# Gated windowed and latent attention followed by hash-routed two-expert feed-forward

A Trainium2 kernel in raw Bass, and a series of changes to it. Each change is traced through the code, then its result is given.

The first phase loops over T tiles of 128 tokens in a software pipeline. The tensor engine writes local scores to `bS[0]` and `bS[1]` and latent scores to `bS[2]`, with masks added by matmul. The vector engine subtracts row maxima into `Pr`, the scalar engine applies the exponential, and `turn` and `weigh` transpose the result and multiply it by the values into `bV`. Normalising, gating, output projection, residual and layer norm follow, and the rows are scattered into `seg` by a hash of the token; the second phase runs `Fori` loops over expert tiles, each applying two neighbouring experts. All ordering between engines is by explicit semaphores, many of whose counts are computed from t, j and k.

## The inputs

The reference program's inputs, by name, type and shape:

~~~text
L0_attn_x: float32 [4, 512, 128]
L0_attn_wq: float32 [128, 128]
L0_attn_wk: float32 [128, 128]
L0_attn_wv: float32 [128, 128]
L0_attn_wgq: float32 [128, 64]
L0_attn_wgk: float32 [128, 64]
L0_attn_wgv: float32 [128, 64]
L0_attn_r_out_w: float32 [64, 128]
L0_attn_gate_local_w: float32 [16, 8]
L0_attn_gate_remote_w: float32 [16, 8]
L0_attn_w_out: float32 [128, 128]
L0_ffn_W1: float32 [8, 128, 512]
L0_ffn_b1: float32 [8, 512]
L0_ffn_W2: float32 [8, 512, 128]
L0_ffn_b2: float32 [8, 128]
~~~

## The kernel

This version passes the check below. Parts that the changes do not touch are left out, as marked.

~~~python
from contextlib import ExitStack
import concourse.bass as bass
from concourse import mybir
ALU = mybir.AluOpType
ACT = mybir.ActivationFunctionType
AX = mybir.AxisListType
F32 = mybir.dt.float32
BF16 = mybir.dt.bfloat16
I32 = mybir.dt.int32
U32 = mybir.dt.uint32
P = 128
NEG = -1.0e30
ROUND = 12582912.0
def bass_windowed_latent_attention_hash_moe(
    nc, x, wq, wk, wv, wgq, wgk, wgv, r_out_w, gate_l, gate_r, w_out, W1, b1, W2, b2, out, seg,
):
    NB, S, D = x.shape
    H, HD = gate_l.shape
    LD = wgq.shape[1]
    LH = LD // HD
    W = 32
    NL = 64
    CH = S // NL
    E, _, F = W1.shape
    FC = F // P
    KT_ = S // P
    T = NB * KT_
    BLK = P // W
    HP = H // 2
    LP = LH // 2
    PW = 2 * HD + 2
    SCALE = float(HD) ** -0.5
    EPS = 1e-5
    SEG = seg.shape[0] // E
    BA = FC // 2
    RING = 4
    XW = D + 1
    with ExitStack() as ctx:
        def sb(name, shape, dt=F32):
            return ctx.enter_context(nc.sbuf_tensor(name, shape, dt))
        def bank(name, dt=F32):
            return ctx.enter_context(nc.psum_tensor(name, [P, 512], dt))
        def sem(name):
            return ctx.enter_context(nc.semaphore(name))
# ... lines 45 to 49 left out
        gcol = sb("gcol", [P, 2])
        ident = sb("ident", [P, P])
        warm = sb("warm", [1, 1])
        half = sb("half", [P, 2])
        blk16 = sb("blk16", [P, H])
        slot4 = sb("slot4", [P, 4])
        gmat = sb("gmat", [P, 2 * H])
        sel_l = sb("sel_l", [P, P], BF16)
        neg_l = sb("neg_l", [P, 2, 2 * W], BF16)
        sel_r = sb("sel_r", [P, P], BF16)
        neg_r = sb("neg_r", [P, KT_, NL], BF16)
        xT = sb("xT", [P, 2, W + S])
        KT = sb("KT", [P, 2, S])
        QT = sb("QT", [P, 2, S])
        Kx = sb("Kx", [P, 2, 4, W + S])
        xp = sb("xp", [P, 2, NL])
        GQT = sb("GQT", [P, 2, S])
        GKs = sb("GKs", [P, 2, NL])
        GKx = sb("GKx", [P, 2, LH, NL])
        GVx = sb("GVx", [P, 2, LP, PW])
        gex = sb("gex", [P, 2, KT_, 2 * H])
        gat = sb("gat", [P, 2, KT_, 2 * H])
        Vx = sb("Vx", [P, 2, BLK, HP, PW])
        Pr = sb("Pr", [P, 2, 3, 512])
        PTs = sb("PTs", [P, 3, 4, P])
        mx = sb("mx", [P, 3, 8])
        rs = sb("rs", [P, 2, HP + LP, 2])
        grs = sb("grs", [P, 2, H])
        loc = sb("loc", [P, 2, D])
        rem = sb("rem", [P, 2, P])
        remT = sb("remT", [P, P])
        att0 = sb("att0", [P, D])
# ... lines 82 to 104 left out
        Z = E
# ... lines 106 to 137 left out
        ident_ok = sem("ident_ok")
        heads_ok = sem("heads_ok")
        masks_ok = sem("masks_ok")
        vconst_ok = sem("vconst_ok")
        pj_ready = sem("pj_ready")
        pj_free = sem("pj_free")
        kx_done = sem("kx_done")
        gk_done = sem("gk_done")
        xp_done = sem("xp_done")
        gat_done = sem("gat_done")
        scores = sem("scores")
        half_done = sem("half_done")
        shifted = sem("shifted")
        exped = sem("exped")
        turned = sem("turned")
        turned_out = sem("turned_out")
        pv_done = sem("pv_done")
        normed = sem("normed")
        remT_up = sem("remT_up")
        remT_out = sem("remT_out")
# ... lines 158 to 199 left out
        def others(t):
            b, k = divmod(t, KT_)
            u = []
            if b + 1 < NB:
                u += {0: [("xT", b + 1), ("K", b + 1)], 1: [("Q", b + 1), ("GQ", b + 1)], 2: [("G", b + 1)], 3: []}[k]
            if k == 0 and 2 <= b <= NB:
                u.append(("R", b - 2))
            if t == T + 2:
                u.append(("R", NB - 1))
            if t == 2:
                u.append(("B", 0))
            return u
# ... lines 212 to 219 left out
        def load_table(eng, tab, entries, ready, most):
            eng.wait_ge(ready, 1)
            return [eng.value_load(tab[0:1, i:i + 1], min_val=0, max_val=most) for i in entries]
        def expand(eng, dst, src, mask, n):
            return eng.tensor_tensor(
                dst, src.unsqueeze(1).to_broadcast([src.shape[0], n, src.shape[1]]),
                mask.unsqueeze(2).to_broadcast([src.shape[0], n, src.shape[1]]), ALU.mult)
        def ahead(eng, *sems, by=1):
            for s in sems:
                eng.sem_inc(s, by)
        @block.sync
        def _(sp):
            xr = x.rearrange("b (k p) d -> b p k d", p=P)
            def load_x(b):
                sp.dma_start(x_tok[:, b * KT_:(b + 1) * KT_, :], xr[b]).then_inc(x_in[b], 16)
# ... lines 235 to 246 left out
            sp.dma_start(seg.rearrange("(e s) w -> s e w", e=E)[0:P, :, :],
                         padrows[:].unsqueeze(1).to_broadcast([P, E, XW])).then_inc(padded, 16)
            for b in range(NB):
                sp.wait_ge(x_in[b], 16)
# ... lines 251 to 257 left out
            def load(row, k):
                sp.dma_start(xs[:], seg[bass.ds(row, P), :]).then_inc(tile_in, 16)
                sp.dma_start(xk[:, bass.ds((k % RING) * XW, XW)], seg[bass.ds(row, P), :]).then_inc(kept, 16)
# ... lines 261 to 274 left out
        def _(pool):
            count = [0]
            def link(ins):
                count[0] += 1
                ins.then_inc(pool_step, 1)
                pool.wait_ge(pool_step, count[0])
            def keep(v, base, pattern, mult, fill=0.0):
                link(nc.gpsimd.affine_select(out=v, in_=v, compare_op=ALU.is_ge, fill=fill, base=base,
                                             pattern=pattern, channel_multiplier=mult))
            link(nc.gpsimd.memset(ident[:], 0.0))
            nc.gpsimd.affine_select(out=ident[:], in_=ident[:], compare_op=ALU.not_equal, fill=1.0, base=0,
                                    pattern=[[-1, P]], channel_multiplier=1).then_inc(ident_ok, 1)
            nc.gpsimd.memset(half[:, 0:1], -0.5)
            nc.gpsimd.memset(half[:, 1:2], EPS)
            link(nc.gpsimd.memset(blk16[:], 1.0))
            keep(blk16[:], 0, [[-HD, H]], 1)
            keep(blk16[:], HD - 1, [[HD, H]], -1)
            link(nc.gpsimd.tensor_tensor(slot4[:], blk16[:, 0:4], blk16[:, 4:8], ALU.add))
            link(nc.gpsimd.tensor_tensor(slot4[:], slot4[:], blk16[:, 8:12], ALU.add))
            nc.gpsimd.tensor_tensor(slot4[:], slot4[:], blk16[:, 12:16], ALU.add).then_inc(heads_ok, 1)
            nc.gpsimd.memset(sel_l[:], 0.0)
            link(nc.gpsimd.memset(neg_l[:], 0.0))
            link(nc.gpsimd.memset(neg_l[W:2 * W, 1, 0:W], NEG))
            v = sel_l[0:W, :].rearrange("r (n q) -> r n q", q=W)
            link(nc.gpsimd.affine_select(out=v, in_=v, compare_op=ALU.not_equal, fill=1.0, base=0,
                                         pattern=[[0, BLK], [-1, W]], channel_multiplier=1))
            v = sel_l[W:2 * W, 0:W]
            link(nc.gpsimd.affine_select(out=v, in_=v, compare_op=ALU.not_equal, fill=1.0, base=0,
                                         pattern=[[-1, W]], channel_multiplier=1))
            keep(neg_l[0:W, :, :], -1, [[0, 2], [1, 2 * W]], -1, NEG)
            nc.gpsimd.affine_select(out=neg_l[0:W, :, :], in_=neg_l[0:W, :, :], compare_op=ALU.is_ge, fill=NEG, base=W,
                                    pattern=[[0, 2], [-1, 2 * W]], channel_multiplier=1).then_inc(masks_ok, 1)
            def latent_masks():
                nc.gpsimd.memset(neg_r[:], 0.0)
                link(nc.gpsimd.memset(sel_r[:], 0.0))
                link(nc.gpsimd.memset(sel_r[0:P // CH, :], 1.0))
                keep(sel_r[0:P // CH, :], 0, [[1, P]], -CH)
                keep(sel_r[0:P // CH, :], CH - 1, [[-1, P]], CH)
                nc.gpsimd.affine_select(
                    out=neg_r[0:P // CH, :, :], in_=neg_r[0:P // CH, :, :], compare_op=ALU.is_ge, fill=NEG, base=0,
                    pattern=[[P // CH, KT_], [-1, NL]], channel_multiplier=1).then_inc(masks_ok, 1)
            def routing_constants():
                nc.gpsimd.memset(ones[:], 1.0)
                link(nc.gpsimd.memset(before[:], 1.0))
                keep(before[:], -1, [[1, P]], -1)
                link(nc.gpsimd.memset(padrows[:], 0.0))
                nc.gpsimd.iota(padrows[:, D:XW].bitcast(I32), pattern=[[0, 1]], base=T * P,
                               channel_multiplier=0).then_inc(pad_ok, 1)
                link(nc.gpsimd.iota(eint[:, 0:E], pattern=[[SEG, E]], base=P, channel_multiplier=0))
                link(nc.gpsimd.iota(eint[:, E:], pattern=[[1, E]], base=-3 * E, channel_multiplier=0))
                link(nc.gpsimd.tensor_copy(efl[:], eint[:]))
                link(nc.gpsimd.tensor_copy(nextrow[:], efl[:, 0:E]))
                link(nc.gpsimd.iota(x1[:, :, D].bitcast(I32), pattern=[[P, T]], base=0, channel_multiplier=1))
            def gate_columns():
                pool.wait_ge(g_in, 32)
                for q in range(2):
                    nc.gpsimd.tensor_scalar(gmat[:, q * H:(q + 1) * H], blk16[:], gcol[:, q:q + 1], None,
                                            ALU.mult).then_inc(gmat_ok, 1)
            def expand_k(b):
                pool.wait_ge(pj_free, pj[("K", b)] + 1)
                expand(nc.gpsimd, Kx[:, b % 2, :, W:], KT[:, b % 2, :], slot4[:], 4).then_inc(kx_done, 1)
            def expand_gk(b):
                pool.wait_ge(pj_free, pj[("G", b)] + 1)
                expand(nc.gpsimd, GKx[:, b % 2, :, :], GKs[:, b % 2, :], blk16[:, 0:LH], LH).then_inc(gk_done, 1)
            def layernorm(t):
                q = t % 2
                pool.wait_ge(stats, t + 1)
                link(nc.gpsimd.tensor_scalar(rstd[:, q, :], mv[:, q, 1:2], EPS, None, ALU.add))
                ins = nc.gpsimd.tensor_tensor(rstd[:, q, :], rstd[:, q, :], half[:, 0:1], ALU.pow)
                if t == T - 1:
                    ins.then_inc(rstd_ok, 1)
                    return
                link(ins)
                nc.gpsimd.tensor_scalar(x1[:, t, 0:D], y[:, q, :], mv[:, q, 0:1], rstd[:, q, :],
                                        ALU.subtract, ALU.mult).then_inc(ln_done, 1)
            def scatter(c):
                pool.wait_ge(placed, c + 1)
                if c == 0:
                    pool.wait_ge(padded, 16)
                for t in chunks[c]:
                    pool.wait_ge(ln_done, t + 1)
                    nc.gpsimd.indirect_dma_start(seg, bass.IndirectOffsetOnAxis(ap=pos[:, t:t + 1], axis=0),
                                                 x1[:, t, :], None).then_inc(scattered, 16)
            latent_masks()
            gate_columns()
            expand_gk(0)
            routing_constants()
            for t in range(T + 3):
                b, k = divmod(t, KT_)
                if t >= 3:
                    layernorm(t - 3)
                if b + 1 < NB and k == 0:
                    expand_k(b + 1)
                if b + 1 < NB and k == 2:
                    expand_gk(b + 1)
                if t == 1:
                    pool.wait_ge(b2_in, 16)
                    nc.gpsimd.tensor_tensor(b2s[:, 0:E - 1, :], b2r[:, 0:E - 1, :], b2r[:, 1:E, :],
                                            ALU.add).then_inc(b2_ok, 1)
                    nc.gpsimd.tensor_tensor(b2s[:, E - 1, :], b2r[:, E - 1, :], b2r[:, 0, :], ALU.add).then_inc(b2_ok, 1)
                if k == 0 and 2 <= b <= NB:
                    scatter(b - 2)
            scatter(NB - 1)
# ... lines 378 to 380 left out
            def store(rows):
                nc.gpsimd.indirect_dma_start(
                    out.rearrange("b s d -> (b s) d"), bass.IndirectOffsetOnAxis(ap=idx[:], axis=0), rows, None,
                    bounds_check=T * P - 1, oob_is_err=False).then_inc(out_in, 16)
            link(nc.gpsimd.tensor_copy(idx[:], padrows[:, D:XW].bitcast(U32)))
            store(padrows[:, 0:D])
            pool.wait_ge(out_in, 16)
            store(padrows[:, 0:D])
            for e in range(E):
                with pool.Fori(first[e], first[e + 1]) as k:
                    pool.wait_ge(bn2, k + 1)
                    nc.gpsimd.tensor_tensor(rstd2[:], mv2[:, 1:2], half[:, 1:2], ALU.add).then_inc(rs1, 1)
                    pool.wait_ge(rs1, k + 1 + RING)
                    nc.gpsimd.tensor_tensor(rstd2[:], rstd2[:], half[:, 0:1], ALU.pow).then_inc(rs2, 1)
                    pool.wait_ge(out_in, k * 16 + 32)
                    nc.gpsimd.tensor_copy(idx[:], xk[:, bass.ds((k % RING) * XW + D, 1)].bitcast(U32)).then_inc(idx_ok, 1)
                    pool.wait_ge(table_ok, 1)
                    pool.wait_ge(idx_ok, k + 1 + RING)
                    pool.wait_ge(yo_ok, k + 1 + RING)
                    store(yo[:])
            pool.wait_ge(table_ok, 1)
            pool.wait_ge(out_in, first[E] * 16 + 32)
        @block.scalar
        def _(act):
            act.dma_start(wk_s[:], wk).then_inc(wk_in, 16)
            act.dma_start(wq_s[:], wq).then_inc(wq_in, 16)
            def take(use):
                kind, n = use
                act.wait_ge(pj_ready, pj[use] + 1)
                q = n % 2
                src = early_bank.get(use, bJ)
# ... lines 412 to 421 left out
                elif kind == "R":
                    if n >= 1:
                        act.wait_ge(placed, n)
                    m = (len(chunks[n]) + 1) * E
                    i = nc.scalar.copy(ranks[:].rearrange("p k e -> p (k e)")[:, 0:m], bJ[:, 0:m])
                elif kind == "V":
                    if n >= 2:
                        act.wait_ge(pv_done, 3 * (n - 1))
                    for c in range(2):
                        h = slice(64 * c, 64 * c + 64)
                        i = nc.scalar.copy(Vx[h, q, :, :, c * HD:(c + 1) * HD],
                                           bJ[h, 0:BLK * D // 2].rearrange("p (n a d) -> p n a d", n=BLK, d=HD))
                else:
# ... lines 435 to 439 left out
                                      1.0 / CH)
                    i = nc.scalar.activation(gex[:, q, :, :],
                                             src[:, P:P + KT_ * 2 * H].rearrange("p (k g) -> p k g", k=KT_),
                                             ACT.Exp, scale=-1.0)
                i.then_inc(pj_free, 1)
            def exp(t, j):
                act.wait_ge(shifted, 3 * t + j + 1)
                v = Pr[:, t % 2, j, :]
                nc.scalar.activation(v, v, ACT.Exp, scale=SCALE).then_inc(exped, 1)
            def turned_copy(t, j):
                u = 3 * t + j
                act.wait_ge(turned, u + 1)
                if t >= 1:
                    act.wait_ge(pv_done, u - 2)
                nc.scalar.copy(PTs[:, j, :, :], bT[u % 2][:].rearrange("p (c q) -> p c q", c=4)).then_inc(turned_out, 1)
            act.wait_ge(ident_ok, 1)
            nc.scalar.activation(warm[:], ident[0:1, 0:1], ACT.Exp)
            act.wait_ge(vconst_ok, 1)
            for use in first_uses:
                take(use)
            for t in range(T + 3):
# ... lines 461 to 463 left out
                if t >= 3:
                    act.wait_ge(attT_up, t - 2)
                    nc.scalar.copy(attT[:], aT).then_inc(attT_out, 1)
                if t < T:
# ... lines 468 to 475 left out
                if 2 <= t < T + 2:
                    act.wait_ge(remT_up, t - 1)
                    nc.scalar.copy(remT[:], rT).then_inc(remT_out, 1)
                for use in others(t):
# ... lines 480 to 485 left out
            for e in range(E):
                a = (e + 1) % E
                with act.Fori(first[e], first[e + 1]) as k:
                    act.wait_ge(up_a, k + 1)
                    act.wait_ge(down, k + 1)
                    for c in range(FC):
                        nc.scalar.activation(ha[:, c, :], bA[:, c * P:(c + 1) * P], ACT.Relu,
                                             bias=b1c[:, e * FC + c:e * FC + c + 1]).then_inc(relu_a, 1)
                    act.wait_ge(up_b, k + 2)
                    for c in range(BA):
                        nc.scalar.activation(hb[:, c, :], bB[:, c * P:(c + 1) * P], ACT.Relu,
                                             bias=b1c[:, a * FC + c:a * FC + c + 1]).then_inc(relu_a, 1)
        @block.vector
        def _(dve):
            count = [0]
            def link(ins):
                count[0] += 1
                ins.then_inc(dve_step, 1)
                dve.wait_ge(dve_step, count[0])
# ... lines 505 to 510 left out
            for c in range(2):
                h = slice(64 * c, 64 * c + 64)
                nc.vector.memset(Vx[h, :, :, :, 2 * HD + c:2 * HD + c + 1], 1.0)
                last = nc.vector.memset(GVx[h, :, :, 2 * HD + c:2 * HD + c + 1], 1.0)
            last.then_inc(vconst_ok, 1)
            def pooled(b):
                dve.wait_ge(pj_free, pj[("xT", b)] + 1)
                nc.vector.tensor_reduce(xp[:, b % 2, :], xT[:, b % 2, W:].rearrange("p (n c) -> p n c", c=CH),
                                        AX.X, ALU.add).then_inc(xp_done, 1)
            def gates(b):
                dve.wait_ge(pj_free, pj[("G", b)] + 1)
                g = gat[:, b % 2, :, :]
                link(nc.vector.tensor_scalar(g, gex[:, b % 2, :, :], 1.0, None, ALU.add))
                link(nc.vector.reciprocal(g, g))
            def shift(t, j):
                u = 3 * t + j
                dve.wait_ge(scores, u + 1)
                s = bS[j][:].rearrange("p (h k) -> p h k", h=8)
                link(nc.vector.tensor_reduce(mx[:, j, :], s, AX.X, ALU.max))
                if t >= 2:
                    dve.wait_ge(turned, u - 5)
                nc.vector.tensor_tensor(Pr[:, t % 2, j, :].rearrange("p (h k) -> p h k", h=8), s,
                                        mx[:, j, :].unsqueeze(2).to_broadcast([P, 8, 2 * W]),
                                        ALU.subtract).then_inc(shifted, 1)
            def normalise(t):
                q, b, k = t % 2, t // KT_, t % KT_
                dve.wait_ge(pv_done, 3 * t + 3)
                pv = bV[:, 0:(HP + LP) * PW].rearrange("p (a c) -> p a c", c=PW)
                link(nc.vector.reciprocal(rs[:, q, :, :], pv[:, :, 2 * HD:]))
                link(nc.vector.tensor_tensor(grs[:, q, :], rs[:, q, 0:HP, :].rearrange("p a c -> p (a c)"),
                                             gat[:, b % 2, k, 0:H], ALU.mult))
                nc.vector.tensor_tensor(
                    loc[:, q, :].rearrange("p (a c d) -> p a c d", c=2, d=HD),
                    pv[:, 0:HP, 0:2 * HD].rearrange("p a (c d) -> p a c d", c=2),
                    grs[:, q, :].rearrange("p (a c) -> p a c", c=2).unsqueeze(3).to_broadcast([P, HP, 2, HD]), ALU.mult)
                nc.vector.tensor_tensor(
                    rem[:, q, 0:LD].rearrange("p (a c d) -> p a c d", c=2, d=HD),
                    pv[:, HP:, 0:2 * HD].rearrange("p a (c d) -> p a c d", c=2),
                    rs[:, q, HP:, :].unsqueeze(3).to_broadcast([P, LP, 2, HD]), ALU.mult).then_inc(normed, 1)
            def gate(t):
                q, b, k = t % 2, t // KT_, t % KT_
                dve.wait_ge(rem_up, t + 1)
                if t >= 1:
                    dve.wait_ge(attT_up, t)
                link(nc.vector.tensor_tensor(
                    att0[:].rearrange("p (h d) -> p h d", d=HD), rM.rearrange("p (h d) -> p h d", d=HD),
                    gat[:, b % 2, k, H:].unsqueeze(2).to_broadcast([P, H, HD]), ALU.mult))
                nc.vector.tensor_tensor(att[:], att0[:], loc[:, q, :], ALU.add).then_inc(gated, 1)
            def residual(t):
                q = t % 2
                dve.wait_ge(proj_up, t + 1)
                if t >= 2:
                    dve.wait_ge(ln_done, t - 1)
                ins = nc.vector.tensor_tensor(y[:, q, :], wO, x_tok[:, t, :], ALU.add)
                ins.then_inc(summed, 1)
                dve.wait_ge(summed, t + 1)
                link(nc.vector.bn_stats(st[:, q, :], y[:, q, :]))
                nc.vector.bn_aggr(mv[:, q, :], st[:, q, :]).then_inc(stats, 1)
            def mark_rounded(c):
                m = len(chunks[c])
                dve.wait_ge(ln_done, chunks[c].stop)
                v = x1[:, chunks[c].start:chunks[c].stop, :]
                link(nc.vector.tensor_tensor(tsum[:, 0:m], v[:, :, 0], v[:, :, 1], ALU.add))
                link(nc.vector.tensor_scalar(near[:, 0:m], tsum[:, 0:m], ROUND, -ROUND, ALU.add, ALU.add))
                link(nc.vector.tensor_tensor(off[:, 0:m], near[:, 0:m], tsum[:, 0:m], ALU.subtract))
            def mark_truncated(c):
                m = len(chunks[c])
                nc.vector.tensor_scalar(over[:, 0:m], off[:, 0:m], 0.0, None, ALU.is_gt)
                link(nc.vector.tensor_scalar(frac[:, 0:m], off[:, 0:m], 0.0, None, ALU.not_equal))
                link(nc.vector.tensor_tensor(near[:, 0:m], near[:, 0:m], over[:, 0:m], ALU.subtract))
                link(nc.vector.scalar_tensor_tensor(frac[:, 0:m], tsum[:, 0:m], 0.0, frac[:, 0:m], ALU.is_lt, ALU.mult))
                link(nc.vector.tensor_tensor(near[:, 0:m], near[:, 0:m], frac[:, 0:m], ALU.add))
            def mark_group(c):
                m = len(chunks[c])
                link(nc.vector.tensor_scalar(off[:, 0:m], near[:, 0:m], 1.0 / E, 3.0 - 0.5 + 0.5 / E, ALU.mult, ALU.add))
                link(nc.vector.tensor_scalar(off[:, 0:m], off[:, 0:m], ROUND, -ROUND, ALU.add, ALU.add))
                link(nc.vector.scalar_tensor_tensor(near[:, 0:m], off[:, 0:m], -float(E), near[:, 0:m],
                                                    ALU.mult, ALU.add))
                nc.vector.tensor_tensor(onehot[:, 0:m, :], near[:, 0:m].unsqueeze(2).to_broadcast([P, m, E]),
                                        efl[:, E:].unsqueeze(1).to_broadcast([P, m, E]),
                                        ALU.is_equal).then_inc(marked, 1)
            def mark(c):
                mark_rounded(c)
                mark_truncated(c)
                mark_group(c)
            def place(c):
                m = len(chunks[c])
                dve.wait_ge(marked, c + 1)
                dve.wait_ge(pj_free, pj[("R", c)] + 1)
                link(nc.vector.tensor_tensor(cand[:, 0:m, :], ranks[:, 0:m, :],
                                             nextrow[:].unsqueeze(1).to_broadcast([P, m, E]), ALU.add))
                link(nc.vector.tensor_tensor(cand[:, 0:m, :], cand[:, 0:m, :], onehot[:, 0:m, :], ALU.mult))
                link(nc.vector.tensor_reduce(posf[:, 0:m], cand[:, 0:m, :], AX.X, ALU.add))
                link(nc.vector.tensor_tensor(nextrow[:], nextrow[:], ranks[:, m, :], ALU.add))
                nc.vector.tensor_copy(pos[:, chunks[c].start:chunks[c].stop], posf[:, 0:m]).then_inc(placed, 1)
# ... lines 606 to 618 left out
            pooled(0)
            dve.wait_ge(pj_free, pj[("K", 0)] + 1)
            dve.wait_ge(heads_ok, 1)
            for o in (slice(0, P), slice(P, S)):
                expand(nc.vector, Kx[:, 0, :, W + o.start:W + o.stop], KT[:, 0, o], slot4[:], 4).then_inc(kx_done, 1)
            for t in range(T + 3):
                b, k = divmod(t, KT_)
                if 2 <= t < T + 2:
                    normalise(t - 2)
                if t < T:
                    shift(t, 0)
                    if k == 1 and b + 1 < NB:
                        pooled(b + 1)
                    if k == 3 and 1 <= b < NB:
                        mark_rounded(b - 1)
                    shift(t, 1)
                    if k == 3 and 1 <= b < NB:
                        mark_truncated(b - 1)
                    if k == 0:
                        gates(b)
                if k == 0 and 2 <= b <= NB:
                    mark_group(b - 2)
                if t >= 3:
                    residual(t - 3)
                if t < T:
                    shift(t, 2)
                if 2 <= t < T + 2:
                    gate(t - 2)
                if t == T + 1:
                    mark(NB - 1)
                if k == 0 and 2 <= b <= NB:
                    place(b - 2)
            place(NB - 1)
            dve.wait_ge(rstd_ok, 1)
            q = (T - 1) % 2
            nc.vector.tensor_scalar(x1[:, T - 1, 0:D], y[:, q, :], mv[:, q, 0:1], rstd[:, q, :],
                                    ALU.subtract, ALU.mult).then_inc(ln_done, 1)
            mark(NB)
            place(NB)
# ... lines 658 to 664 left out
            def column_copy(k):
                dve.wait_ge(xT_up, k + 2)
                dve.wait_ge(up_b, k + 1)
                nc.vector.tensor_copy(xsT[:], bX[:, 0:P]).then_inc(xT_out, 1)
            def finish(k):
                dve.wait_ge(rs2, k + RING)
                dve.wait_ge(out_in, k * 16 + 16)
                nc.vector.tensor_scalar(yo[:], y2[:], mv2[:, 0:1], rstd2[:, 0:1],
                                        ALU.subtract, ALU.mult).then_inc(yo_ok, 1)
            column_copy(0)
            for e in range(E):
                a = (e + 1) % E
                with dve.Fori(first[e], first[e + 1]) as k:
                    dve.wait_ge(up_b, k + 2)
                    dve.wait_ge(down, k + 1)
                    for c in range(BA, FC):
                        nc.vector.tensor_scalar(hb[:, c, :], bC[:, c * P:(c + 1) * P], b1c[:, a * FC + c:a * FC + c + 1],
                                                0.0, ALU.add, ALU.max).then_inc(relu_b, 1)
                    column_copy(k + 1)
                    finish(k)
                    dve.wait_ge(down, k + 2)
                    nc.vector.tensor_tensor(ysum[:], bY[:, 0:D], b2s[:, e, :], ALU.add).then_inc(biased, 1)
                    dve.wait_ge(biased, k + 2)
                    dve.wait_ge(kept, k * 16 + 16)
                    nc.vector.scalar_tensor_tensor(y2[:], ysum[:], 0.5, xk[:, bass.ds((k % RING) * XW, D)],
                                                   ALU.mult, ALU.add).then_inc(y_ok, 1)
                    dve.wait_ge(y_ok, k + 2)
                    nc.vector.bn_stats(st2[:], y2[:]).then_inc(bn1, 1)
# ... lines 693 to 697 left out
        def _(pe):
            mm = nc.tensor.matmul
            def half_heads(w, c):
                return w[:].rearrange("p (a c d) -> p a c d", c=2, d=HD)[:, :, c, :]
            def fill(use):
                kind, n = use
                if use in early_bank:
                    pe.wait_ge(pj_free, pj[("xT", 0)] + 1)
                elif use == ("V", 0):
                    pe.wait_ge(pj_free, pj[("xT", 0)] + 1)
                elif pj[use] >= 1:
                    pe.wait_ge(pj_free, pj[use])
                q = n % 2
                dst = early_bank.get(use, bJ)
                if kind == "xT":
                    pe.wait_ge(x_in[n], 16)
                    for i in range(KT_):
                        last = nc.tensor.transpose(bJ[:, i * P:(i + 1) * P], x_tok[:, n * KT_ + i, :], ident[:])
                elif kind == "K":
                    if n == 0:
                        pe.wait_ge(wk_in, 16)
                    last = mm(dst[:], wk_s[:], xT[:, q, W:], start=True, stop=True)
                elif kind == "Q":
                    if n == 0:
                        pe.wait_ge(wq_in, 16)
                    last = mm(dst[:], wq_s[:], xT[:, q, W:], start=True, stop=True)
                elif kind == "GQ":
                    if n == 0:
                        pe.wait_ge(wgq_in, 16)
                    last = mm(dst[:], wgq_s[:], xT[:, q, W:], start=True, stop=True)
                elif kind == "B":
                    pe.wait_ge(b_in, 16)
                    last = nc.tensor.transpose(bJ[:, 0:E * FC], b1r[:], ident[0:E * FC, 0:E * FC])
                elif kind == "R":
                    pe.wait_ge(marked, n + 1)
                    m = len(chunks[n])
                    oh = onehot[:].rearrange("p k e -> p (k e)")
                    mm(bJ[:, 0:m * E], before[:], oh[:, 0:m * E], start=True, stop=False, skip_group_check=True)
                    for i in range(1, m + 1):
                        last = mm(bJ[:, i * E:(m + 1) * E], ones[:], oh[:, 0:(m + 1 - i) * E], start=False,
                                  stop=(i == m), skip_group_check=True)
                elif kind == "G":
                    pe.wait_ge(xp_done, n + 1)
                    if n == 0:
                        pe.wait_ge(wg_in, 32)
                        pe.wait_ge(gmat_ok, 2)
                        pe.wait_ge(pj_free, pj[("Q", 0)] + 1)
                    mm(dst[:, 0:NL], wgk_s[:], xp[:, q, :], start=True, stop=True)
                    for r in range(BLK):
                        mm(dst[r * W:(r + 1) * W, NL:NL + LD // 2], xp[:, q, (r % 2) * W:(r % 2 + 1) * W],
                           half_heads(wgv_s, r // 2), start=True, stop=True)
                    for i in range(KT_):
                        last = mm(dst[:, P + i * 2 * H:P + (i + 1) * 2 * H], QT[:, q, i * P:(i + 1) * P], gmat[:],
                                  start=True, stop=True)
                else:
                    b, k = divmod(n, KT_)
                    for i in range(BLK):
                        o = k * P + i * W
                        for r in range(BLK):
                            w = o + (r % 2) * W
                            last = mm(bJ[r * W:(r + 1) * W, i * D // 2:(i + 1) * D // 2], xT[:, b % 2, w:w + W],
                                      half_heads(wv_s, r // 2), start=True, stop=True)
                last.then_inc(pj_ready, 1)
            def free_scores(t, j):
                if t >= 1:
                    pe.wait_ge(shifted, 3 * t + j - 2)
            def mask(t, j):
                if t == 0 and j != 1:
                    pe.wait_ge(masks_ok, 1 + j // 2)
                k = t % KT_
                if j < 2:
                    sel, neg = sel_l, neg_l[:, 1 if k == 0 else 0, :]
                else:
                    sel, neg = sel_r, neg_r[:, k, :]
                mm(bS[j][:], sel[:], neg.unsqueeze(1).to_broadcast([P, 8, 2 * W]),
                   start=(j == 2), stop=False, skip_group_check=True)
            def score_rows(t, half):
                b, k = divmod(t, KT_)
                q = b % 2
                if t <= 1 and half == 0:
                    pe.wait_ge(kx_done, t + 1)
                    pe.wait_ge(pj_free, pj[("Q", 0)] + 1)
                elif k == 0 and half == 0:
                    pe.wait_ge(kx_done, b + 2)
                    pe.wait_ge(pj_free, pj[("Q", b)] + 1)
                for i in range(BLK):
                    o = k * P + i * W
                    for j in range(2):
                        g = 2 * j + half
                        last = mm(bS[j][i * W:(i + 1) * W, half * 256:(half + 1) * 256],
                                  QT[g * W:(g + 1) * W, q, o:o + W], Kx[g * W:(g + 1) * W, q, :, o:o + 2 * W],
                                  start=(half == 0), stop=(half == 1), skip_group_check=True)
                last.then_inc(*((scores, 2) if half == 1 else (half_done, 1)))
            def score_latent(t):
                b, k = divmod(t, KT_)
                if k == 0:
                    pe.wait_ge(gk_done, b + 1)
                mm(bS[2][:], GQT[:, b % 2, k * P:(k + 1) * P], GKx[:, b % 2, :, :].rearrange("p h n -> p (h n)"),
                   start=False, stop=True, skip_group_check=True).then_inc(scores, 1)
            def turn(t, j):
                u = 3 * t + j
                pe.wait_ge(exped, u + 1)
                if u >= 2:
                    pe.wait_ge(turned_out, u - 1)
                for c in range(4):
                    last = nc.tensor.transpose(bT[u % 2][:, c * P:(c + 1) * P], Pr[:, t % 2, j, c * P:(c + 1) * P], ident[:])
                last.then_inc(turned, 1)
            def weigh(t, j):
                u, q = 3 * t + j, t % 2
                pe.wait_ge(turned_out, u + 1)
                if j == 0:
                    pe.wait_ge(pj_free, pj[("V", t)] + 1)
                    if t >= 1:
                        pe.wait_ge(normed, t)
                for c in range(4):
                    a = 4 * j + c
                    if j < 2:
                        for i in range(BLK):
                            last = mm(bV[i * W:(i + 1) * W, a * PW:(a + 1) * PW], PTs[:, j, c, i * W:(i + 1) * W],
                                      Vx[:, q, i, a, :], start=True, stop=True)
                    else:
                        last = mm(bV[:, a * PW:(a + 1) * PW], PTs[:, j, c, :], GVx[:, (t // KT_) % 2, c, :],
                                  start=True, stop=True)
                last.then_inc(pv_done, 1)
            pe.wait_ge(ident_ok, 1)
            pe.wait_ge(vconst_ok, 1)
            for use in first_uses:
                fill(use)
            for t in range(T + 3):
                for j in range(2):
                    if 1 <= t <= T:
                        turn(t - 1, j)
                if t >= 3:
                    pe.wait_ge(gated, t - 2)
                    nc.tensor.transpose(aT, att[:], ident[:]).then_inc(attT_up, 1)
                if t < T:
                    if t == 0:
                        pe.wait_ge(wv_in, 16)
                    fill(("V", t))
                    free_scores(t, 1)
                    score_rows(t, 0)
                    mask(t, 0)
                    mask(t, 1)
                    pe.wait_ge(half_done, t + 1)
                    score_rows(t, 1)
                    for use in early_uses if t == 0 else []:
                        fill(use)
                if 1 <= t <= T:
                    weigh(t - 1, 0)
                    weigh(t - 1, 1)
                if t >= 3:
                    pe.wait_ge(attT_out, t - 2)
                    mm(wO, attT[:], wout_s[:], start=True, stop=True).then_inc(proj_up, 1)
                if 1 <= t <= T:
                    turn(t - 1, 2)
                if t < T:
                    free_scores(t, 2)
                    mask(t, 2)
                    score_latent(t)
                if 2 <= t < T + 2:
                    pe.wait_ge(normed, t - 1)
                    if t >= 3:
                        pe.wait_ge(summed, t - 2)
                    nc.tensor.transpose(rT, rem[:, t % 2, :], ident[:]).then_inc(remT_up, 1)
                for use in others(t)[0:1]:
                    fill(use)
                if 1 <= t <= T:
                    weigh(t - 1, 2)
                if 2 <= t < T + 2:
                    if t == 2:
                        pe.wait_ge(wo_in, 32)
                    pe.wait_ge(remT_out, t - 1)
                    mm(rM, remT[:], rout_s[:], start=True, stop=True).then_inc(rem_up, 1)
                for use in others(t)[1:]:
                    fill(use)
            fill(("R", NB))
            pe.wait_ge(f_in, 32)
            ahead(pe, xT_up, up_b, down)
            first = [0] + load_table(pe, tile_table, range(1, E + 1), table_ok, T + E)
            def columns(k):
                pe.wait_ge(tile_in, (k + 1) * 16)
                pe.wait_ge(xT_out, k + 1)
                nc.tensor.transpose(bX[:, 0:P], xs[:, 0:D], ident[:]).then_inc(xT_up, 1)
            columns(0)
            for e in range(E):
                a = (e + 1) % E
                with pe.Fori(first[e], first[e + 1]) as k:
                    pe.wait_ge(xT_out, k + 2)
                    pe.wait_ge(relu_a, k * (FC + BA) + 1)
                    for c in range(FC):
                        last = mm(bA[:, c * P:(c + 1) * P], w1_s[:, e, c * P:(c + 1) * P], xsT[:], start=True, stop=True)
                    last.then_inc(up_a, 1)
                    pe.wait_ge(relu_b, k * (FC - BA) + 1)
                    for c in range(FC):
                        last = mm((bB if c < BA else bC)[:, c * P:(c + 1) * P], w1_s[:, a, c * P:(c + 1) * P], xsT[:], start=True, stop=True)
                    last.then_inc(up_b, 1)
                    pe.wait_ge(biased, k + 1)
                    for c in range(FC):
# ... lines 896 to 898 left out
                    for c in range(FC):
# ... lines 900 to 903 left out
                        last = mm(bY[:, 0:D], hb[:, c, :], w2_s[:, a, c, :], start=False, stop=(c == FC - 1))
                    last.then_inc(down, 1)
_INS = ["L0_attn_x", "L0_attn_wq", "L0_attn_wk", "L0_attn_wv", "L0_attn_wgq", "L0_attn_wgk", "L0_attn_wgv",
        "L0_attn_r_out_w", "L0_attn_gate_local_w", "L0_attn_gate_remote_w", "L0_attn_w_out",
        "L0_ffn_W1", "L0_ffn_b1", "L0_ffn_W2", "L0_ffn_b2"]
def kernel(**inputs):
# ... lines 910 to 915 left out
    for name in _INS:
        a = _np.ascontiguousarray(inputs[name])
        arrays[f"in_{name}"] = a
        args.append(nc.dram_tensor(f"in_{name}", a.shape, _mybir.dt.from_np(a.dtype), kind="ExternalInput").ap())
    shape = inputs["L0_attn_x"].shape
    args.append(nc.dram_tensor("out0", shape, F32, kind="ExternalOutput").ap())
    n = shape[0] * shape[1]
    experts = inputs["L0_ffn_W1"].shape[0]
    args.append(nc.dram_tensor("groups", (experts * (n + P), P + 1), F32, kind="Internal").ap())
# ... lines 925 to 928 left out
~~~

## The check

Each version is built for the chip and then run in the instruction-level simulator with its race detector on. The run must end, and the outputs must be finite and agree with the reference within bounds. A version can fail by a data race (a PSUM bank conflict among them), a semaphore race, a deadlock, NaN or inf, wrong values, a read of memory that it has not written, or a refusal by the build. The simulator fills memory that was never written with NaN and refuses most reads of bytes that still belong to an earlier tile.

## Change 1, to the kernel above

~~~diff
--- before.py
+++ after.py
@@ -786,7 +786,7 @@
                         g = 2 * j + half
                         last = mm(bS[j][i * W:(i + 1) * W, half * 256:(half + 1) * 256],
                                   QT[g * W:(g + 1) * W, q, o:o + W], Kx[g * W:(g + 1) * W, q, :, o:o + 2 * W],
-                                  start=(half == 0), stop=(half == 1), skip_group_check=True)
+                                  start=(half == 0), stop=False, skip_group_check=True)
                 last.then_inc(*((scores, 2) if half == 1 else (half_done, 1)))
             def score_latent(t):
                 b, k = divmod(t, KT_)
~~~

The change passes stop=False, in place of stop=(half == 1), to every matmul of score_rows. Two things are to be checked: whether shift may read complete scores from bS[0] and bS[1] when no first-phase matmul there carries stop=True, and whether the start=True matmuls of the next tile's score_rows(t, 0) begin both banks afresh.

`shift(t, j)` reads `bS[j]` after `dve.wait_ge(scores, u + 1)`. The last matmul of `score_rows(t, 1)` raises `scores` to 3t + 2, which releases j = 0 and j = 1. Matmuls complete in program order, so that increment also stands for both masks and the 8 matmuls of each half. The stop flag moves no data: the Trainium skill, in "PSUM — Partial Sum Buffer", finds that `last_mm` has no observable effect and allows a synchronised read inside a group. The scores read are complete.

Before the next `score_rows(t, 0)`, `free_scores(t, 1)` waits for `shifted` at 3t - 1, reached when `shift(t - 1, 1)` has finished. Each matmul of half 0 passes `start=True`, which clears the written bits of the whole 2 KiB bank in quadrant i, however the previous group ended. With i from 0 to 3 and j from 0 to 1, both banks are cleared in all four quadrants. `mask` then adds on columns 0 to 255, overwrites columns 256 to 511 where the bits are clear, and half 1 adds there. Every tile starts afresh.

Verdict: it passes the check.

Result: the version passed the check.

## Change 2, to the kernel above

This one passes the check and is taken as given; some later changes start from it.

~~~diff
--- before.py
+++ after.py
@@ -72,7 +72,8 @@
         Vx = sb("Vx", [P, 2, BLK, HP, PW])
         Pr = sb("Pr", [P, 2, 3, 512])
         PTs = sb("PTs", [P, 3, 4, P])
-        mx = sb("mx", [P, 3, 8])
+        mx = sb("mx", [P, 3, 8], BF16)
+        minus = sb("minus", [P, P], BF16)
         rs = sb("rs", [P, 2, HP + LP, 2])
         grs = sb("grs", [P, 2, H])
         loc = sb("loc", [P, 2, D])
@@ -147,7 +148,9 @@
         gat_done = sem("gat_done")
         scores = sem("scores")
         half_done = sem("half_done")
+        maxed = sem("maxed")
         shifted = sem("shifted")
+        minus_ok = sem("minus_ok")
         exped = sem("exped")
         turned = sem("turned")
         turned_out = sem("turned_out")
@@ -292,6 +295,9 @@
             link(nc.gpsimd.tensor_tensor(slot4[:], blk16[:, 0:4], blk16[:, 4:8], ALU.add))
             link(nc.gpsimd.tensor_tensor(slot4[:], slot4[:], blk16[:, 8:12], ALU.add))
             nc.gpsimd.tensor_tensor(slot4[:], slot4[:], blk16[:, 12:16], ALU.add).then_inc(heads_ok, 1)
+            link(nc.gpsimd.memset(minus[:], 0.0))
+            nc.gpsimd.affine_select(out=minus[:], in_=minus[:], compare_op=ALU.not_equal, fill=-1.0, base=0,
+                                    pattern=[[-1, P]], channel_multiplier=1).then_inc(minus_ok, 1)
             nc.gpsimd.memset(sel_l[:], 0.0)
             link(nc.gpsimd.memset(neg_l[:], 0.0))
             link(nc.gpsimd.memset(neg_l[W:2 * W, 1, 0:W], NEG))
@@ -443,9 +449,11 @@
                                              ACT.Exp, scale=-1.0)
                 i.then_inc(pj_free, 1)
             def exp(t, j):
-                act.wait_ge(shifted, 3 * t + j + 1)
-                v = Pr[:, t % 2, j, :]
-                nc.scalar.activation(v, v, ACT.Exp, scale=SCALE).then_inc(exped, 1)
+                u = 3 * t + j
+                act.wait_ge(shifted, u + 1)
+                if t >= 2:
+                    act.wait_ge(turned, u - 5)
+                nc.scalar.activation(Pr[:, t % 2, j, :], bS[j][:], ACT.Exp, scale=SCALE).then_inc(exped, 1)
             def turned_copy(t, j):
                 u = 3 * t + j
                 act.wait_ge(turned, u + 1)
@@ -522,16 +530,13 @@
                 g = gat[:, b % 2, :, :]
                 link(nc.vector.tensor_scalar(g, gex[:, b % 2, :, :], 1.0, None, ALU.add))
                 link(nc.vector.reciprocal(g, g))
-            def shift(t, j):
+            def largest(t, j):
                 u = 3 * t + j
                 dve.wait_ge(scores, u + 1)
-                s = bS[j][:].rearrange("p (h k) -> p h k", h=8)
-                link(nc.vector.tensor_reduce(mx[:, j, :], s, AX.X, ALU.max))
-                if t >= 2:
-                    dve.wait_ge(turned, u - 5)
-                nc.vector.tensor_tensor(Pr[:, t % 2, j, :].rearrange("p (h k) -> p h k", h=8), s,
-                                        mx[:, j, :].unsqueeze(2).to_broadcast([P, 8, 2 * W]),
-                                        ALU.subtract).then_inc(shifted, 1)
+                if t >= 1:
+                    dve.wait_ge(shifted, u - 2)
+                nc.vector.tensor_reduce(mx[:, j, :], bS[j][:].rearrange("p (h k) -> p h k", h=8),
+                                        AX.X, ALU.max).then_inc(maxed, 1)
             def normalise(t):
                 q, b, k = t % 2, t // KT_, t % KT_
                 dve.wait_ge(pv_done, 3 * t + 3)
@@ -626,12 +631,12 @@
                 if 2 <= t < T + 2:
                     normalise(t - 2)
                 if t < T:
-                    shift(t, 0)
+                    largest(t, 0)
                     if k == 1 and b + 1 < NB:
                         pooled(b + 1)
                     if k == 3 and 1 <= b < NB:
                         mark_rounded(b - 1)
-                    shift(t, 1)
+                    largest(t, 1)
                     if k == 3 and 1 <= b < NB:
                         mark_truncated(b - 1)
                     if k == 0:
@@ -641,7 +646,7 @@
                 if t >= 3:
                     residual(t - 3)
                 if t < T:
-                    shift(t, 2)
+                    largest(t, 2)
                 if 2 <= t < T + 2:
                     gate(t - 2)
                 if t == T + 1:
@@ -760,7 +765,7 @@
                 last.then_inc(pj_ready, 1)
             def free_scores(t, j):
                 if t >= 1:
-                    pe.wait_ge(shifted, 3 * t + j - 2)
+                    pe.wait_ge(exped, 3 * t + j - 2)
             def mask(t, j):
                 if t == 0 and j != 1:
                     pe.wait_ge(masks_ok, 1 + j // 2)
@@ -793,7 +798,13 @@
                 if k == 0:
                     pe.wait_ge(gk_done, b + 1)
                 mm(bS[2][:], GQT[:, b % 2, k * P:(k + 1) * P], GKx[:, b % 2, :, :].rearrange("p h n -> p (h n)"),
-                   start=False, stop=True, skip_group_check=True).then_inc(scores, 1)
+                   start=False, stop=False, skip_group_check=True).then_inc(scores, 1)
+            def take_off(t, j):
+                if t == 0 and j == 0:
+                    pe.wait_ge(minus_ok, 1)
+                pe.wait_ge(maxed, 3 * t + j + 1)
+                mm(bS[j][:], minus[:], mx[:, j, :].unsqueeze(2).to_broadcast([P, 8, 2 * W]),
+                   start=False, stop=True, skip_group_check=True).then_inc(shifted, 1)
             def turn(t, j):
                 u = 3 * t + j
                 pe.wait_ge(exped, u + 1)
@@ -845,6 +856,8 @@
                 if 1 <= t <= T:
                     weigh(t - 1, 0)
                     weigh(t - 1, 1)
+                if t < T:
+                    take_off(t, 0)
                 if t >= 3:
                     pe.wait_ge(attT_out, t - 2)
                     mm(wO, attT[:], wout_s[:], start=True, stop=True).then_inc(proj_up, 1)
@@ -854,6 +867,7 @@
                     free_scores(t, 2)
                     mask(t, 2)
                     score_latent(t)
+                    take_off(t, 1)
                 if 2 <= t < T + 2:
                     pe.wait_ge(normed, t - 1)
                     if t >= 3:
@@ -868,6 +882,8 @@
                         pe.wait_ge(wo_in, 32)
                     pe.wait_ge(remT_out, t - 1)
                     mm(rM, remT[:], rout_s[:], start=True, stop=True).then_inc(rem_up, 1)
+                if t < T:
+                    take_off(t, 2)
                 for use in others(t)[1:]:
                     fill(use)
             fill(("R", NB))
~~~

## Change 3, on top of change 2

~~~diff
--- before.py
+++ after.py
@@ -791,7 +791,7 @@
                         g = 2 * j + half
                         last = mm(bS[j][i * W:(i + 1) * W, half * 256:(half + 1) * 256],
                                   QT[g * W:(g + 1) * W, q, o:o + W], Kx[g * W:(g + 1) * W, q, :, o:o + 2 * W],
-                                  start=(half == 0), stop=(half == 1), skip_group_check=True)
+                                  start=(half == 0), stop=False, skip_group_check=True)
                 last.then_inc(*((scores, 2) if half == 1 else (half_done, 1)))
             def score_latent(t):
                 b, k = divmod(t, KT_)
@@ -867,7 +867,6 @@
                     free_scores(t, 2)
                     mask(t, 2)
                     score_latent(t)
-                    take_off(t, 1)
                 if 2 <= t < T + 2:
                     pe.wait_ge(normed, t - 1)
                     if t >= 3:
@@ -882,8 +881,6 @@
                         pe.wait_ge(wo_in, 32)
                     pe.wait_ge(remT_out, t - 1)
                     mm(rM, remT[:], rout_s[:], start=True, stop=True).then_inc(rem_up, 1)
-                if t < T:
-                    take_off(t, 2)
                 for use in others(t)[1:]:
                     fill(use)
             fill(("R", NB))
~~~

The change passes stop=False to all score_rows matmuls and removes the calls take_off(t, 1) and take_off(t, 2). Two things are to be checked: whether bS[0] may be read by largest while its accumulation group has no stop, and whether shifted still reaches every count that exp and largest wait for.

`largest(0, 0)` passes `dve.wait_ge(scores, u + 1)` once the last matmul of `score_rows(0, 1)` has completed. Matmuls complete in program order, on the chip PSUM permits a synchronised read inside an open group, and the matmuls of this group pass `skip_group_check=True`, so `bS[0]` may be read; `take_off(0, 0)` waits for `maxed` before writing it.

`shifted` is raised by `take_off`, and the call that remains is `take_off(t, 0)`: one increment per tile against waits of 3t + j + 1 in `exp`. In trip 0 the count reaches 1. `exp(0, 0)` passes and `exped` becomes 1, while `exp(0, 1)` needs `shifted` at 2.

The second increment belongs to `take_off(1, 0)`. Ahead of it in the tensor engine's stream is `turn(0, 1)`, which needs `exped` at 2, hence `exp(0, 1)`. That closes the circle. Fills before it wait on `pj_free`, raised by the same scalar engine, and can only stop the tensor engine sooner. The vector engine parks in `largest(1, 0)`, with `scores` at 3 of 4. The maxima no longer subtracted from `bS[1]` and `bS[2]` are a second fault, but `exp` never gets there.

Verdict: it deadlocks.

Result: the version deadlocked.

~~~text
DeadlockException: Deadlock detected!
simulate(): machine quiescent with 64 timeline(s) still parked — deadlock:
  core 0 I-1157: parked on SemWait { wait: SyncWait { sync_type: semaphore, id: 125, ant_name: Some("shifted"), wait_mode: sem_ge_imm, wait_value: Some(2), wait_reg: None }, receive_overhead_ns: 8 }
  core 0 I-1159: parked on DeviceAcquire { device: Engine { engine: Activation, component: WAIT_STAGE }, role: OTHER, parts: DeviceParts { mask: 65535, mode: 0 } }
  core 0 I-1161: parked on DeviceAcquire { device: Engine { engine: Activation, component: WAIT_STAGE }, role: OTHER, parts: DeviceParts { mask: 65535, mode: 0 } }
  core 0 I-1163: parked on DeviceAcquire { device: Engine { engine: Activation, component: WAIT_STAGE }, role: OTHER, parts: DeviceParts { mask: 65535, mode: 0 } }
[cut]
~~~

## Change 4, on top of change 2

~~~diff
--- before.py
+++ after.py
@@ -791,7 +791,7 @@
                         g = 2 * j + half
                         last = mm(bS[j][i * W:(i + 1) * W, half * 256:(half + 1) * 256],
                                   QT[g * W:(g + 1) * W, q, o:o + W], Kx[g * W:(g + 1) * W, q, :, o:o + 2 * W],
-                                  start=(half == 0), stop=(half == 1), skip_group_check=True)
+                                  start=(half == 0), stop=False, skip_group_check=True)
                 last.then_inc(*((scores, 2) if half == 1 else (half_done, 1)))
             def score_latent(t):
                 b, k = divmod(t, KT_)
~~~

The change passes stop=False to every score_rows matmul, so that in the first phase take_off carries the only stop=True for bS[0] and bS[1]. Two things are to be checked: whether largest reads complete scores from a bank whose accumulation group is still open, and whether take_off adds to those scores and does not overwrite them.

`score_rows(t, 1)` attaches its increment of `scores` by 2 to its last matmul. The Trainium skill, in "TensorE: Matmul & The Clock Gate", states that matmuls start and complete in program order. At count 3t + 2 the 8 matmuls of half 0, both masks and the 8 of half 1 have therefore landed; `largest(t, 0)` needs 3t + 1 and `largest(t, 1)` needs 3t + 2. On the chip PSUM permits a synchronised read inside an open group, the matmuls of this group pass `skip_group_check=True`, and the next writer of the bank, `take_off(t, j)`, is held by `pe.wait_ge(maxed, 3 * t + j + 1)`. The reads are complete and undisturbed.

`take_off` passes `start=False`, so it adds wherever the written bit is set. Half 0 cleared the bits of each quadrant and set those of columns 0 to 255; `mask(t, j)` then set all 512 columns on 128 partitions. The next `start=True` into `bS[0]` or `bS[1]` is in `score_rows(t + 1, 0)`, behind `free_scores(t + 1, 1)`, which needs `exped` at 3t + 2. Those exponentials wait for `shifted` from `take_off(t, 0)` and `take_off(t, 1)`. No clear falls between, so each bank ends as score minus maximum.

Verdict: it passes the check.

Result: the version passed the check.

## Change 5, on top of change 4

~~~diff
--- before.py
+++ after.py
@@ -449,11 +449,9 @@
                                              ACT.Exp, scale=-1.0)
                 i.then_inc(pj_free, 1)
             def exp(t, j):
-                u = 3 * t + j
-                act.wait_ge(shifted, u + 1)
-                if t >= 2:
-                    act.wait_ge(turned, u - 5)
-                nc.scalar.activation(Pr[:, t % 2, j, :], bS[j][:], ACT.Exp, scale=SCALE).then_inc(exped, 1)
+                act.wait_ge(shifted, 3 * t + j + 1)
+                v = Pr[:, t % 2, j, :]
+                nc.scalar.activation(v, v, ACT.Exp, scale=SCALE).then_inc(exped, 1)
             def turned_copy(t, j):
                 u = 3 * t + j
                 act.wait_ge(turned, u + 1)
~~~

The change makes exp work in place on Pr, where it read bS[j] before, and drops its wait on turned. Two things are to be checked: whether turn has finished reading the Pr slot of tile t - 2 before exp writes it, and whether Pr[:, t % 2, j, :] holds the shifted scores when exp reads it.

`turn(t - 2, j)` reads `Pr[:, t % 2, j, :]` in trip t - 1 of the tensor engine. `exp(t, j)` still waits for `shifted` at 3t + j + 1, raised by `take_off(t, j)` in trip t. Transposes and matmuls of one engine complete in program order, so that count already implies that `turn(t - 2, j)` has finished. Dropping the wait on `turned` leaves the slot safe to overwrite.

In the version it starts from, `largest` writes `mx[:, j, :]`, and `take_off` subtracts the maximum inside `bS[j]`; the tensor engine can write only PSUM. The shifted scores therefore live in `bS[j]`, and the increment of `shifted` announces that bank. They reached `Pr` through the activation that the diff removes, with input `bS[j][:]` and output `Pr[:, t % 2, j, :]`.

Now input and output are both `v = Pr[:, t % 2, j, :]`, and `exp` was the step that filled that buffer. At t = 0 and j = 0 the wait on `shifted` at 1 is met by `take_off(0, 0)`, and the activation then reads slot 0 of `Pr` before anything has put scores in it. The scores in `bS[0]` go unread by `exp`, and the first read of `Pr` takes unwritten bytes.

Verdict: it reads memory that it has not written, or goes out of bounds.

Result: the version read memory that it had not written, or went out of bounds.

~~~text
RuntimeError: Attempt to read data for sbuf tensor Pr (id: 38) accessed memory that's uninitialized
~~~

## Change 6, to the kernel above

~~~diff
--- before.py
+++ after.py
@@ -838,7 +838,6 @@
                     score_rows(t, 0)
                     mask(t, 0)
                     mask(t, 1)
-                    pe.wait_ge(half_done, t + 1)
                     score_rows(t, 1)
                     for use in early_uses if t == 0 else []:
                         fill(use)
~~~

The change removes the tensor engine's wait on half_done between the mask matmuls and score_rows(t, 1). Two things are to be checked: whether the matmuls of the two halves, which use different row groups, stay ordered where they write the same bank of bS, and whether half 1 with start=False accumulates correctly with what mask wrote.

In `score_rows`, g is 2 * j + half, and the stationary operand is `QT[g * W:(g + 1) * W, q, o:o + W]`. For `bS[0]`, half 0 loads partitions 0 to 31 and half 1 partitions 32 to 63: two row tiles of the 32 by 32 mode. For each i both write partitions 32i to 32i + 31 of the bank, half 0 in columns 0 to 255 and half 1 in columns 256 to 511. The bank and quadrant are shared though the bytes differ.

What is left between them is program order and the two masks, whose one wait at t = 0 is on `masks_ok` from gpsimd. Program order fixes the order of starts and completions; it does not make one matmul finish before the next starts. The Trainium skill, in "PSUM — Partial Sum Buffer", says that different row tiles may not access one bank at the same time and that software must synchronise them; the error was measured for different row tiles of one tiling mode, from 4 fp32 columns per matmul. The pair is unordered at t = 0 with i = 0.

The flags are right: half 0 clears the bank's bits, `mask` overwrites columns 256 to 511, and half 1 adds. The unordered writes to `bS[0]` decide.

Verdict: it fails with a data race.

Result: the version failed with a data race.

~~~text
PsumBankConflict: PSUM bank conflict (core 0): PE WRITE(bS0) and the earlier PE WRITE(bS0) both use PSUM bank 0, partitions 0-31, and nothing orders them: the earlier instruction is PE instruction #23 and engine PE is only synchronized with PE instructions through #6. PSUM collision: two Tensor Engine matmuls from different row tiles (stationary operands at SBUF partitions 0 and 32, tiling mode 32x32) write the same PSUM bank quadrant (partitions 0-31 and 0-31) without ordering. The PE array runs different row tiles of one tiling mode concurrently; on trn2 this is NRT error 1004 (PSUM_COLLISION) at 4 or more fp32 columns per matmul and silently wrong sums at 1-2 columns. Order the two with a semaphore wait, or put them on different banks. (neuron-cc's scheduler fences such pairs, in a pass concourse does not run; Tile serializes the accesses to each PSUM bank.)
[cut]
~~~
